# Vector-engine setup order: the mixing-weight split and value-weight centring move behind the layer-norm loop, with a semaphore of their own for the centring and a renumbered routing chain

A Trainium2 kernel in raw Bass, reviewed for correctness before it was run.

## The reference

~~~python
import numpy as np
import jax
import jax.numpy as jnp
def _softmax(x, axis=-1):
    return jax.nn.softmax(x, axis=axis)
def _gelu(x):
    return jax.nn.gelu(x, approximate=True)
def _silu(x):
    return jax.nn.silu(x)
def _sigmoid(x):
    return jax.nn.sigmoid(x)
def _layernorm(x, axis=-1, eps=1e-05):
    m = jnp.mean(x, axis=axis, keepdims=True)
    v = jnp.var(x, axis=axis, keepdims=True)
    return (x - m) / jnp.sqrt(v + eps)
def _scatter_add(tgt, idx, src, axis=0):
    return tgt.at[idx].add(src)
def _segment_sum(src, seg, n):
    return jax.ops.segment_sum(src, seg, n)
kernel_name = 'mk_prb_d1_jaxref_r4_582514'
def setup_inputs(seed: int=0):
    np.random.seed(seed)
    _w = jnp.asarray
    def _L0_attn_setup():
        import jax, jax.numpy as jnp
        import numpy as np
        HEAD = 64
        def wkv6(r, k, v, w, u):
            B, T, C = r.shape
            N = C // HEAD
            shp = lambda a: a.reshape(B, T, N, HEAD).transpose(1, 0, 2, 3)
            rT, kT, vT = (shp(r), shp(k), shp(v))
            dT = jnp.exp(shp(w))
            uu = u[None]
            def step(S, inp):
                rt, kt, vt, dt = inp
                kv = vt[..., :, None] * kt[..., None, :]
                yt = jnp.einsum('bnj,bnij->bni', rt, S + uu[..., None, :] * kv)
                S = S * dt[..., None, :] + kv
                return (S, yt)
            S0 = jnp.zeros((B, N, HEAD, HEAD), r.dtype)
            _, ys = jax.lax.scan(step, S0, (rT, kT, vT, dT))
            return ys.transpose(1, 0, 2, 3).reshape(B, T, C)
        key = jax.random.key(seed)
        B, T, C = (2, 256, 256)
        N = C // HEAD
        depth, layer_id = (24, 12)
        r01 = layer_id / (depth - 1)
        r1a0 = 1.0 - layer_id / depth
        ddd = np.arange(C, dtype=np.float64) / C
        miu_x = (1.0 - ddd ** (0.6 * r1a0 ** 0.9)).reshape(1, 1, C).astype(np.float32)
        lam = np.stack([1.0 - ddd ** (0.9 * r1a0), 1.0 - ddd ** (0.9 * r1a0) - 0.4 * r01, 1.0 - ddd ** (0.4 * r1a0) - 0.6 * r01, 1.0 - ddd ** (0.2 * r1a0), 1.0 - ddd ** (0.2 * r1a0)]).reshape(5, 1, 1, C).astype(np.float32)
        n = np.arange(C, dtype=np.float64)
        td_miu = (-6.0 + 5.5 * (n / (C - 1)) ** (0.85 + 1.0 * r01 ** 0.5)).reshape(1, 1, C).astype(np.float32)
        zigzag = ((n + 1) % 3 - 1) * 0.1
        u = (r01 * (2.5 - n / (C - 1)) + zigzag).reshape(N, HEAD).astype(np.float32)
        ks = jax.random.split(key, 12)
        unif = lambda k, shape, s: jax.random.uniform(k, shape, jnp.float32, -s, s)
        x = jax.random.normal(ks[0], (B, T, C), jnp.float32)
        return {'x': x, 'miu_x': jnp.asarray(miu_x), 'lam': jnp.asarray(lam), 'A': unif(ks[1], (C, 160), 0.01), 'Bp': unif(ks[2], (5, 32, C), 0.01), 'td_miu': jnp.asarray(td_miu), 'tdA': unif(ks[3], (C, 64), 0.01), 'tdB': unif(ks[4], (64, C), 0.01), 'u': jnp.asarray(u), 'Wk': unif(ks[5], (C, C), 0.05 / C ** 0.5), 'Wv': unif(ks[6], (C, C), 0.5 / C ** 0.5), 'Wr': unif(ks[7], (C, C), 0.5 / C ** 0.5), 'Wo': unif(ks[8], (C, C), 0.5 / C ** 0.5), 'Wg1': unif(ks[9], (C, 160), 0.01), 'Wg2': unif(ks[10], (160, C), 0.01), 'gamma': jnp.ones((C,), jnp.float32), 'beta': jnp.zeros((C,), jnp.float32)}
    _L0_attn_in = _L0_attn_setup()
    def _L0_ffn_setup():
        import jax, jax.numpy as jnp
        import numpy as np
        B, S, D, H, E = (4, 512, 256, 512, 8)
        key = jax.random.key(seed)
        ks = jax.random.split(key, 8)
        scale = 0.02
        return {'x': jax.random.normal(ks[0], (B, S, D), dtype=jnp.float32), 'Wr': jax.random.normal(ks[1], (D, E), dtype=jnp.float32) * scale, 'br': jnp.zeros((E,), dtype=jnp.float32), 'W1': jax.random.normal(ks[2], (E, D, H), dtype=jnp.float32) * scale, 'b1': jnp.zeros((E, H), dtype=jnp.float32), 'W2': jax.random.normal(ks[3], (E, H, D), dtype=jnp.float32) * scale, 'b2': jnp.zeros((E, D), dtype=jnp.float32)}
    _L0_ffn_in = _L0_ffn_setup()
    _d = {'L0_attn_x': _L0_attn_in['x'], 'L0_attn_miu_x': _L0_attn_in['miu_x'], 'L0_attn_lam': _L0_attn_in['lam'], 'L0_attn_A': _L0_attn_in['A'], 'L0_attn_Bp': _L0_attn_in['Bp'], 'L0_attn_td_miu': _L0_attn_in['td_miu'], 'L0_attn_tdA': _L0_attn_in['tdA'], 'L0_attn_tdB': _L0_attn_in['tdB'], 'L0_attn_u': _L0_attn_in['u'], 'L0_attn_Wk': _L0_attn_in['Wk'], 'L0_attn_Wv': _L0_attn_in['Wv'], 'L0_attn_Wr': _L0_attn_in['Wr'], 'L0_attn_Wo': _L0_attn_in['Wo'], 'L0_attn_Wg1': _L0_attn_in['Wg1'], 'L0_attn_Wg2': _L0_attn_in['Wg2'], 'L0_attn_gamma': _L0_attn_in['gamma'], 'L0_attn_beta': _L0_attn_in['beta'], 'L0_ffn_Wr': _L0_ffn_in['Wr'], 'L0_ffn_br': _L0_ffn_in['br'], 'L0_ffn_W1': _L0_ffn_in['W1'], 'L0_ffn_b1': _L0_ffn_in['b1'], 'L0_ffn_W2': _L0_ffn_in['W2'], 'L0_ffn_b2': _L0_ffn_in['b2']}
    _x0 = _d['L0_attn_x']
    _d['L0_attn_x'] = jax.random.normal(jax.random.fold_in(jax.random.key(seed), 1), (4, 1024, 256), dtype=_x0.dtype)
    del _x0
    return _d
def reference(L0_attn_x, L0_attn_miu_x, L0_attn_lam, L0_attn_A, L0_attn_Bp, L0_attn_td_miu, L0_attn_tdA, L0_attn_tdB, L0_attn_u, L0_attn_Wk, L0_attn_Wv, L0_attn_Wr, L0_attn_Wo, L0_attn_Wg1, L0_attn_Wg2, L0_attn_gamma, L0_attn_beta, L0_ffn_Wr, L0_ffn_br, L0_ffn_W1, L0_ffn_b1, L0_ffn_W2, L0_ffn_b2):
    def _L0_attn_ref(x, miu_x, lam, A, Bp, td_miu, tdA, tdB, u, Wk, Wv, Wr, Wo, Wg1, Wg2, gamma, beta):
        import jax, jax.numpy as jnp
        import numpy as np
        HEAD = 64
        def wkv6(r, k, v, w, u):
            B, T, C = r.shape
            N = C // HEAD
            shp = lambda a: a.reshape(B, T, N, HEAD).transpose(1, 0, 2, 3)
            rT, kT, vT = (shp(r), shp(k), shp(v))
            dT = jnp.exp(shp(w))
            uu = u[None]
            def step(S, inp):
                rt, kt, vt, dt = inp
                kv = vt[..., :, None] * kt[..., None, :]
                yt = jnp.einsum('bnj,bnij->bni', rt, S + uu[..., None, :] * kv)
                S = S * dt[..., None, :] + kv
                return (S, yt)
            S0 = jnp.zeros((B, N, HEAD, HEAD), r.dtype)
            _, ys = jax.lax.scan(step, S0, (rT, kT, vT, dT))
            return ys.transpose(1, 0, 2, 3).reshape(B, T, C)
        B, T, C = x.shape
        N = C // HEAD
        x_last = jnp.concatenate([jnp.zeros_like(x[:, :1]), x[:, :-1]], axis=1)
        b_a = x_last - x
        xx = x + b_a * miu_x
        h = jnp.tanh(xx @ A).reshape(5, B * T, 32)
        miu = jnp.einsum('smk,skc->smc', h, Bp).reshape(5, B, T, C) + lam
        x5 = x[None] + b_a[None] * miu
        w_in, k_in, v_in, r_in, g_in = (x5[0], x5[1], x5[2], x5[3], x5[4])
        w = td_miu + jnp.tanh(w_in @ tdA) @ tdB
        k = k_in @ Wk.T * jnp.exp(jnp.minimum(w, 0.0))
        v = v_in @ Wv.T
        r = r_in @ Wr.T
        g = jnp.tanh(g_in @ Wg1) @ Wg2
        y = wkv6(r, k, v, w, u)
        yh = y.reshape(B, T, N, HEAD)
        mean = yh.mean(-1, keepdims=True)
        var = yh.var(-1, keepdims=True)
        yn = (yh - mean) / jnp.sqrt(var + 1e-05 * N)
        yn = yn.reshape(B, T, C) * gamma + beta
        return yn * g @ Wo.T
    def _L0_ffn_ref(x, Wr, br, W1, b1, W2, b2):
        import jax, jax.numpy as jnp
        import numpy as np
        B, S, D, H, E = (4, 512, 256, 512, 8)
        d = x.shape[-1]
        tokens = x.reshape(-1, d)
        logits = tokens @ Wr + br
        probs = jax.nn.softmax(logits, axis=-1)
        expert = jnp.argmax(probs, axis=-1)
        max_prob = jnp.take_along_axis(probs, expert[:, None], axis=-1)
        h = jax.nn.relu(jnp.einsum('td,edh->teh', tokens, W1) + b1[None])
        y = jnp.einsum('teh,ehd->ted', h, W2) + b2[None]
        out = jnp.take_along_axis(y, expert[:, None, None], axis=1)[:, 0, :]
        return (out * max_prob).reshape(x.shape)
    x = L0_attn_x
    xn = _layernorm(x, axis=-1)
    x = x + _L0_attn_ref(xn, L0_attn_miu_x, L0_attn_lam, L0_attn_A, L0_attn_Bp, L0_attn_td_miu, L0_attn_tdA, L0_attn_tdB, L0_attn_u, L0_attn_Wk, L0_attn_Wv, L0_attn_Wr, L0_attn_Wo, L0_attn_Wg1, L0_attn_Wg2, L0_attn_gamma, L0_attn_beta) + _L0_ffn_ref(xn, L0_ffn_Wr, L0_ffn_br, L0_ffn_W1, L0_ffn_b1, L0_ffn_W2, L0_ffn_b2)
    return x
_drawn_inputs = setup_inputs
def setup_inputs(seed=0):
    import zlib
    import numpy as np
    out = dict(_drawn_inputs(seed))
    spreads = {'L0_attn_gamma': (1.0, 0.6),
     'L0_attn_beta': (0.0, 0.8),
     'L0_ffn_br': (0.0, 0.34),
     'L0_ffn_b1': (0.0, 0.8),
     'L0_ffn_b2': (0.0, 0.393)}
    factors = {'L0_attn_miu_x': 8.0,
     'L0_attn_lam': 8.0,
     'L0_attn_A': 8.0,
     'L0_attn_Bp': 8.0,
     'L0_attn_td_miu': 8.0,
     'L0_attn_tdA': 8.0,
     'L0_attn_tdB': 8.0,
     'L0_attn_u': 8.0,
     'L0_attn_Wk': 8.0,
     'L0_attn_Wv': 8.0,
     'L0_attn_Wr': 8.0,
     'L0_attn_Wo': 8.0,
     'L0_attn_Wg1': 8.0,
     'L0_attn_Wg2': 8.0,
     'L0_ffn_W1': 3.218}
    for name, (base, spread) in spreads.items():
        noise = np.random.default_rng([zlib.crc32(name.encode()), seed]).standard_normal(out[name].shape)
        drawn = base * np.exp(spread * noise) if base else spread * noise
        out[name] = jnp.asarray(drawn.astype(out[name].dtype))
    for name, factor in factors.items():
        out[name] = (out[name] * factor).astype(out[name].dtype)
    return out
~~~

## The kernel before

This version passed the check below.

Parts that the change does not touch are left out, as marked.

~~~python
from contextlib import ExitStack
import numpy as np
import concourse.bass as bass
from concourse import mybir
F32 = mybir.dt.float32
F32R = mybir.dt.float32r
I32 = mybir.dt.int32
U32 = mybir.dt.uint32
ALU = mybir.AluOpType
ACT = mybir.ActivationFunctionType
AX = mybir.AxisListType
P = 128
NB, T, C = 4, 1024, 256
TOK = NB * T
CC = C // P
HEAD = 64
H2 = P // HEAD
NT = TOK // P
NCH = T // P
HID, E = 512, 8
HC = HID // P
LORA, NS = 32, 5
GR = NS * LORA
TDR = 64
GROUPS = CC * H2
EPS_LN = 1e-5
EPS_GN = 1e-5 * GROUPS
LEAF = 64
LEVELS = [0, 1, 2, 4, 8, 16, 32]
UB = NB // 2
UN = UB * P
NU = 2 * NCH
FT = (TOK + E * (P - 1)) // P
EACH = [0 if h == 0 else 2 if h % 3 == 1 and h != 4 else 3 for h in range(NU - 2)]
FIRST = [sum(EACH[:h]) for h in range(NU - 1)]
LAST = list(range(FIRST[-1], FT))
MX, TDM, UU, LAM = [CC * n for n in range(4)]
NVEC = LAM + CC * NS
IDN, TRI, ONE = 0, P, 2 * P
SPARE = 3 * P
LOW = SPARE + 1
NCONST = LOW + 1
RANK8 = 0
TILE_AT = RANK8 + E * NT
TILE_NO = TILE_AT + E * NT
IOTA = TILE_NO + FT * (E - 1)
ROW = IOTA + P
NROUTE = ROW + NT
CODES = NS * TOK
COLS = CC * UN
CHUNK_TOT = sum(COLS // B for B in (1, 2, 4, 8, 16, 32, 64))
NLEV = len(LEVELS)
NPAIR = NLEV
WIDE = LEAF + LEAF // 2
LSTEP = 512 // (CC * UB)
NGROW = 7
NJ = 2 * NB
TC5 = NS * P
CSN, CRN = 64, 32
# ... lines 60 to 65 left out
def program(nc, io):
    with ExitStack() as ctx:
        def sb(name, shape, dt=F32):
            return ctx.enter_context(nc.sbuf_tensor(name, shape, dt))
# ... lines 70 to 72 left out
        b1c = sb("b1c", [P, E * HC])
        bst = sb("bst", [P, NS, C], F32R)
        tdA = sb("tdA", [P, CC, TDR])
        tdB = sb("tdB", [UB * TDR, C])
# ... lines 77 to 85 left out
        S = sb("S", [P, 2, UB * CC, P])
        slot = sb("slot", [P, NT], I32)
        place = sb("place", [P, 2, NT], I32)
        placef = sb("placef", [P, 2, NT])
        src_row = sb("src_row", [P, FT], I32)
        dst_row = sb("dst_row", [P, FT], I32)
        spare = sb("spare", [P, FT])
        of_row = sb("of_row", [P, FT, 2])
        prob = sb("prob", [P, NT])
        expert = sb("expert", [1, FT], I32)
        small = sb("small", [P, 96])
        cd = sb("cd", [P, 2, NS, UN])
        mix = sb("mix", [P, 3, CC, UB, P])
        ba = sb("ba", [P, CC, UB, P])
        R = sb("R", [P, 2, CC, UB, P])
        K = sb("K", [P, 2, CC, UB, P])
        D = sb("D", [P, 2, 2 * CC * UN])
        V = sb("V", [P, 2, UB, C])
# ... lines 104 to 106 left out
        AT = sb("AT", [P, 2, H2, CC, UB, P])
        AP_ = sb("AP_", [P, H2, CC, UB, LEAF])
# ... lines 109 to 120 left out
        gn2 = sb("gn2", [P, 2, UB * GROUPS])
        gv, gy = (gn2[:, n, :] for n in range(2))
        G2 = ctx.enter_context(nc.psum_tensor("G2", [P, 1024], F32))
        F2 = ctx.enter_context(nc.psum_tensor("F2", [P, 1024], F32))
        YB = ctx.enter_context(nc.psum_tensor("YB", [P, 1024], F32))
        G = [G2[:, 0:512], G2[:, 512:1024]]
        FA, FB = F2[:, 0:512], F2[:, 512:1024]
        LL = ctx.enter_context(nc.psum_tensor("LL", [P, 1024], F32))
        L = [LL[:, 0:512], LL[:, 512:1024]]
        pairs = LL[:, :].rearrange("p (g n) -> p g n", n=LSTEP)
        Y, BB = YB[:, 0:512], YB[:, 512:1024]
        xn_d = nc.dram_tensor("xn_d", [1 + TOK, C], F32, kind="Internal").ap()
        cd_d = nc.dram_tensor("cd_d", [2 * LORA, CODES], F32, kind="Internal").ap()
        s = {n: ctx.enter_context(nc.semaphore("s_" + n)) for n in (
            "cv cn c1 c2 w x0 x1 x2 x3 x4 x5 x6 x7 xk ck0 ck1 z_pool omx bn ag ve rs nm xna xnd tr tc sc lg xx hm h hi lo "
            "ls bst wvc ew1 ew2 "
            "step exp cnt slot att ohp inv back srow drow ex "
            "cr0 cr1 "
            "ba mm m x tA tw tB d km k vm v rm r gm tg th tx gx "
            "ru lev a gr big spread "
            "kT kt y sq S_dec sm S_new gg va gv gy yg ym yb z zt zc om o st0 st1 "
            "xs0 xs1 b20 b21 bp fxt fx fw fhm fh fym fy ys0 ys1 "
            "out").split()}
        def cvec(col, cc):
            return vec[:, col + cc:col + cc + 1]
        def flat(a):
            return a.rearrange("p b n -> p (b n)")
        def flat4(a):
            return a.rearrange("p c b n -> p (c b n)")
        def heads(a):
            return a.rearrange("p (g i) -> p g i", i=HEAD)
        def bcast(a, n):
            return a.rearrange("p (g o) -> p g o", o=1).broadcast_to([a.shape[0], a.shape[1], n])
        ident = con[:, IDN:IDN + P]
        tgh = con[:, TRI:TRI + UN]
        aT = AT[:, 0].rearrange("p h c b n -> p (h c b n)")
        aT1 = AT[:, 1].rearrange("p h c b n -> p (h c b n)")
        rout = aT1[:, 0:NROUTE]
        xall = w1[:, 0:NT * C].rearrange("p (n c) -> p n c", n=NT)
        xxb = [D[:, u, :].rearrange("p (c n) -> p c n", c=CC) for u in range(2)]
        at_row = w2[:, 0:NT * P].rearrange("p (t n) -> p t n", n=P)
        at_tile = w2[:, NT * P:NT * (P + 2 * FT)].rearrange("p (t f) -> p t f", f=2 * FT)
        xtok = w2[:, 0:NT * C].rearrange("p (n c) -> p n c", n=NT)
        codes_f = [t[:, :, :, :, :].rearrange("p u c b n -> p (u c b n)")[:, 0:TC5] for t in (R, K)]
        cdf = cd[:, :, :, :].rearrange("p u s n -> p (u s n)")
        codes_h = [cdf[:, 2 * u * TC5:(2 * u + 1) * TC5] for u in range(2)]
        codes_hl = [cdf[:, 2 * u * TC5:(2 * u + 2) * TC5].rearrange("p (x n) -> p x n", x=2) for u in range(2)]
        codes_l = [cdf[:, (2 * u + 1) * TC5:(2 * u + 2) * TC5] for u in range(2)]
        lgs = w1s[:, 0, :, :].rearrange("p k n -> p (k n)")[:, 0:NT * E]
        wA = tg[:, 0, 0:CC * GR].rearrange("p (c n) -> p c n", c=CC)
        wrt = w1s[:, 1, 0, 0:CC * E].rearrange("p (c n) -> p c n", c=CC)
# ... lines 172 to 199 left out
        USE = {n: i for i, n in enumerate(("m0", "m1", "tw", "m2", "d", "k", "m3", "v", "m4", "r", "tg"))}
# ... lines 201 to 204 left out
        def setup_done(eng):
# ... lines 206 to 209 left out
            eng.wait_ge(s["lo"], NJ)
            eng.wait_ge(s["ls"], 1)
        def tensor_program(pe):
            def ln_transpose(j):
                pe.wait_ge(s["xna"], j + 1)
                pe.wait_ge(s["xnd"], j + 1)
                if j == 0:
                    pe.wait_ge(s["cn"], 16)
                elif j > 1:
                    pe.wait_ge(s["sc"], j - 1)
                for cc in range(CC):
# ... lines 221 to 229 left out
                i1.then_inc(s["lg"])
            def ln_codes(j):
                pe.wait_ge(s["xx"], j + 1)
                if j == 0:
                    pe.wait_ge(s["c1"], 48)
                else:
                    pe.wait_ge(s["h"], j)
                for g in range(NS):
                    for cc in range(CC):
                        for t in range(4):
                            i1 = pe.matmul(YB[LORA * t:LORA * (t + 1), g * P:(g + 1) * P], wA[:, cc, LORA * g:LORA * (g + 1)],
                                           xxb[j % 2][:, cc, t * P:(t + 1) * P], start=(cc == 0), stop=(cc == 1), tile_position=(0, LORA * t))
                i1.then_inc(s["hm"])
            def counts():
                oh = flat(res[:, 0, :, :])[:, 256:512]
                pe.wait_ge(s["step"], 8)
                pe.matmul(L[1][:, 0:NT * E], con[:, TRI:TRI + P], oh, start=True, stop=True)
                pe.matmul(L[1][:, NT * E:2 * NT * E], con[:, ONE:ONE + P], oh, start=True, stop=True).then_inc(s["cnt"])
            def table(g):
                pe.wait_ge(s["att"], 3)
                pe.wait_ge(s["ohp"], g + 1)
                for t in range(8 * g, 8 * g + 8):
                    i1 = pe.matmul(Y[:, 0:2 * FT], at_row[:, t, :], at_tile[:, t, :], start=(t == 0), stop=(t == NT - 1))
                if g == 3:
                    i1.then_inc(s["inv"])
            def mixed(u, c, n):
                q = seq(u, c)
                if n == 0:
                    pe.wait_ge(s[f"cr{u}"], CRN * (c + 1))
                    if q:
                        pe.wait_ge(s["r"], q)
                    else:
                        pe.wait_ge(s["bst"], 1)
                        pe.wait_ge(s["sc"], NJ - 1)
                elif n == 1:
                    if q:
                        pe.wait_ge(s["tg"], q)
                elif n == 2:
                    pe.wait_ge(s["m"], nth(u, c, 1))
                elif n == 3:
                    pe.wait_ge(s["d"], q + 1)
                else:
                    pe.wait_ge(s["m"], nth(u, c, 3))
                bk = bank(u, c, f"m{n}")
                for cc in range(CC):
                    i1 = pe.matmul(bk[:, cc * UN:(cc + 1) * UN], bst[:, n, cc * P:(cc + 1) * P], cd[:, u, n, :].bitcast(F32R), start=True, stop=True)
                i1.then_inc(s["mm"])
            def decay_down(u, c):
# ... lines 278 to 286 left out
            def decay_up(u, c):
# ... lines 288 to 290 left out
                for cc in range(CC):
                    for h in range(H2):
                        for b in range(UB):
                            rows, at = slice(TDR * b, TDR * (b + 1)), slice(HEAD * h, HEAD * (h + 1))
                            i1 = pe.matmul(both(u, c)[at, b, cc * P:(cc + 1) * P], tdB[rows, cc * P + HEAD * h:cc * P + HEAD * (h + 1)], tw[rows, :],
                                           start=True, stop=True, tile_position=(TDR * b, HEAD * h))
                i1.then_inc(s["tB"])
            def project(u, c, name, w, n):
# ... lines 299 to 345 left out
            def level(u, c, li):
# ... lines 347 to 349 left out
                B = LEVELS[li]
# ... lines 351 to 439 left out
            def tokens(f):
                pe.wait_ge(s[f"xs{f % 2}"], 16 * (f // 2 + 1))
                if f == 0:
                    pe.wait_ge(s["ex"], 1)
                else:
                    pe.wait_ge(s["fh"], f)
# ... lines 446 to 458 left out
            def down(f):
                pe.wait_ge(s["fh"], f + 1)
                if f == 0:
                    pe.wait_ge(s["ew2"], 128)
                for k in range(HC):
                    i1 = pe.matmul(FB[:, 0:C], hsT[:, k, :], w2[:, bass.ds(number[f] * (HC * C) + k * C, C)], start=(k == 0), stop=(k == HC - 1))
# ... lines 465 to 517 left out
                    ln_logits(j - 1)
            pe.wait_ge(s["w"], 208)
            mixed(0, 0, 0)
            mixed(0, 0, 1)
            decay_down(0, 0)
            mixed(0, 0, 2)
            decay_up(0, 0)
            key(0, 0)
            mixed(0, 0, 3)
            counts()
            pe.wait_ge(s["wvc"], 1)
            value(0, 0)
            mixed(0, 0, 4)
            receptance(0, 0)
            setup_done(pe)
            pe.wait_ge(s["step"], 9)
            first_levels(0, 0)
            mixed(1, 0, 0)
            gate_down(0, 0)
            mixed(1, 0, 1)
            level(0, 0, 2)
            decay_down(1, 0)
            mixed(1, 0, 2)
            level(0, 0, 3)
            decay_up(1, 0)
            level(0, 0, 4)
            key(1, 0)
            mixed(1, 0, 3)
            level(0, 0, 5)
            value(1, 0)
            mixed(1, 0, 4)
# ... lines 549 to 587 left out
        def vector_program(dve):
            def moments(j):
# ... lines 590 to 600 left out
                dve.wait_ge(s["ag"], j + 1)
                dve.tensor_scalar(rs, mv[:, :, 1], EPS_LN, None, ALU.add).then_inc(s["ve"])
            def normalise(j):
                st, mv, rs, nm = moments_of(j)
                dve.wait_ge(s["rs"], j + 1)
                dve.scalar_tensor_tensor(nm, mv[:, :, 0], -1.0, rs, ALU.mult, ALU.mult).then_inc(s["nm"])
                for t in (2, 3):
                    i1 = dve.tensor_scalar(xtok[:, 4 * j + t, :], xall[:, 4 * j + t, :], mv[:, t, 0:1], rs[:, t:t + 1], ALU.subtract, ALU.mult)
                i1.then_inc(s["xnd"])
            def shifted(j):
                dve.wait_ge(s["tc"], j + 1)
                dve.wait_ge(s["sc"], j + 1)
                for cc in range(CC):
                    i1 = dve.scalar_tensor_tensor(xxb[j % 2][:, cc, :], xrow(j, 0)[:, cc, :], cvec(MX, cc), xxb[j % 2][:, cc, :], ALU.mult, ALU.add)
                i1.then_inc(s["xx"])
            def low_codes(j):
                dve.wait_ge(s["hi"], j + 1)
                if j > 1:
                    dve.wait_ge(s[f"ck{j % 2}"], CSN * (j // 2))
                dve.tensor_tensor(codes_l[j % 2].bitcast(F32R), codes_f[j % 2], codes_h[j % 2], ALU.subtract).then_inc(s["lo"])
            def logits():
                dve.wait_ge(s["lg"], NJ)
                dve.wait_ge(s["c1"], 48)
                dve.tensor_tensor(Lg, L[0][:, 0:NT * E].rearrange("p (t e) -> p t e", e=E),
                                  brr[:, :].rearrange("p (o e) -> p o e", o=1).broadcast_to([P, NT, E]), ALU.add).then_inc(s["ls"])
            def weights():
                dve.wait_ge(s["c2"], 80)
                dve.tensor_copy(bst[:, :, :], braw).then_inc(s["step"])
                dve.wait_ge(s["step"], 1)
                at = slice(2 * LORA, 4 * LORA)
                dve.tensor_tensor(bst[at, :, :], braw[at, :, :], bst[at, :, :].bitcast(F32), ALU.subtract).then_inc(s["bst"])
            def centred():
                mwv = small[:, 48:56]
                wv3 = wv[:, :, :].rearrange("p c (h i) -> p (c h) i", i=HEAD)
                dve.wait_ge(s["w"], 208)
                dve.tensor_reduce(mwv, wv3, AX.X, ALU.add).then_inc(s["step"])
                dve.wait_ge(s["step"], 2)
                dve.tensor_scalar(mwv, mwv, 1.0 / HEAD, None, ALU.mult).then_inc(s["step"])
                raw = sq[:, 0, :]
                dve.tensor_copy(wg2x[:, :], raw).then_inc(s["gx"])
                dve.wait_ge(s["gx"], 1)
                at = slice(2 * LORA, 4 * LORA)
                dve.tensor_tensor(wg2x[at, :], raw[at, :], wg2x[at, :].bitcast(F32), ALU.subtract).then_inc(s["gx"])
                dve.wait_ge(s["step"], 3)
                dve.tensor_tensor(wv3, wv3, bcast(mwv, HEAD), ALU.subtract).then_inc(s["wvc"])
            def area(n):
                return flat(res[:, n // 2, :, :])[:, 256 * (n % 2):256 * (n % 2) + 256].rearrange("p (t e) -> p t e", e=E)
            ex, oh, pre, tot = (area(n) for n in range(4))
            Lg = lgs.rearrange("p (t e) -> p t e", e=E)
            m1 = small[:, 0:NT]
            tl, en = small[:, 32:40], small[:, 40:48]
            rank8 = rout[:, RANK8:RANK8 + NT * E].rearrange("p (t e) -> p t e", e=E)
            def step(n, i1):
                i1.then_inc(s["step"])
                dve.wait_ge(s["step"], n)
            def less_maximum():
                dve.wait_ge(s["ls"], 1)
                step(4, dve.tensor_reduce(m1, Lg, AX.X, ALU.max))
                dve.tensor_tensor(ex, Lg, bcast(m1, E), ALU.subtract).then_inc(s["step"])
            def probabilities():
                dve.wait_ge(s["exp"], 1)
                step(6, dve.tensor_reduce(m1, ex, AX.X, ALU.add))
                dve.reciprocal(m1, m1).then_inc(s["step"])
            def largest():
                dve.wait_ge(s["step"], 7)
                dve.tensor_tensor(ex, ex, bcast(m1, E), ALU.mult).then_inc(s["ve"])
                dve.wait_ge(s["ve"], NJ + 1)
                dve.tensor_reduce(prob[:, :], ex, AX.X, ALU.max).then_inc(s["ve"])
                dve.wait_ge(s["ve"], NJ + 2)
                dve.tensor_tensor(oh, ex, bcast(prob[:, :], E), ALU.is_equal).then_inc(s["ve"])
                dve.wait_ge(s["ve"], NJ + 3)
                dve.wait_ge(s["c2"], 80)
                dve.tensor_tensor(oh, oh, rank8, ALU.mult).then_inc(s["ve"])
                dve.wait_ge(s["ve"], NJ + 4)
                dve.tensor_reduce(m1, oh, AX.X, ALU.max).then_inc(s["ve"])
                dve.wait_ge(s["ve"], NJ + 5)
                dve.tensor_tensor(oh, rank8, bcast(m1, E), ALU.is_equal).then_inc(s["step"])
            def totals_of_tiles():
                dve.wait_ge(s["step"], 9)
                for e in range(E):
                    i1 = dve.tensor_tensor_scan(ex[:, :, e], tot[:, :, e], tot[:, :, e], 0.0, ALU.add, ALU.bypass)
                step(10, i1)
            def tiles_of_experts():
                cnt = ex[:, NT - 1, :]
                cmp = lgs.rearrange("p (e j) -> p e j", e=E)
                tile_at = rout[:, TILE_AT:TILE_AT + E * NT].rearrange("p (e j) -> p e j", e=E)
                step(11, dve.tensor_tensor(cmp, bcast(cnt, NT), tile_at, ALU.is_gt))
                step(12, dve.tensor_reduce(tl, cmp, AX.X, ALU.add))
                step(13, dve.tensor_tensor_scan(en, tl, tl, 0.0, ALU.add, ALU.bypass))
                step(14, dve.tensor_tensor(tl, en, tl, ALU.subtract))
                step(15, dve.tensor_scalar(tl, tl, float(P), None, ALU.mult))
            def places():
                step(16, dve.tensor_tensor(pre, pre, ex, ALU.add))
                step(17, dve.tensor_tensor(pre, pre, tot, ALU.subtract))
                step(18, dve.tensor_tensor(pre, pre, tl.rearrange("p (o e) -> p o e", o=1).broadcast_to([P, NT, E]), ALU.add))
            def slots():
                step(19, dve.tensor_tensor(pre, pre, oh, ALU.mult))
                step(20, dve.tensor_reduce(m1, pre, AX.X, ALU.add))
                dve.tensor_copy(slot[:, :], m1).then_inc(s["slot"])
            def places_of_tiles():
                dve.wait_ge(s["slot"], 1)
                dve.tensor_scalar(place[:, 0, :], slot[:, :], 7, None, ALU.logical_shift_right).then_inc(s["slot"])
                dve.tensor_scalar(place[:, 1, :], slot[:, :], P - 1, None, ALU.bitwise_and).then_inc(s["slot"])
                dve.wait_ge(s["slot"], 3)
                dve.tensor_copy(placef[:, :, :], place[:, :, :]).then_inc(s["slot"])
                dve.wait_ge(s["slot"], 4)
                dve.wait_ge(s["xk"], 16 * (NJ + 1))
                dve.wait_ge(s["tr"], NJ)
                iota = rout[:, IOTA:IOTA + FT].rearrange("p (o f) -> p o f", o=1).broadcast_to([P, NT, FT])
                dve.tensor_tensor(at_tile[:, :, 0:FT], iota, bcast(placef[:, 0, :], FT), ALU.is_equal).then_inc(s["att"])
            def at_rows(g):
                iota = rout[:, IOTA:IOTA + P].rearrange("p (o n) -> p o n", o=1).broadcast_to([P, 8, P])
                dve.tensor_tensor(at_row[:, 8 * g:8 * g + 8, :], iota, bcast(placef[:, 1, 8 * g:8 * g + 8], P), ALU.is_equal).then_inc(s["ohp"])
            def table():
                dve.wait_ge(s["inv"], 1)
                dve.tensor_copy(of_row[:, :, :], Y[:, 0:2 * FT].rearrange("p (x f) -> p f x", x=2)).then_inc(s["back"])
            def rows_of_tiles():
                dve.wait_ge(s["back"], 1)
                dve.tensor_copy(src_row[:, :], of_row[:, :, 0]).then_inc(s["srow"])
                dve.scalar_tensor_tensor(spare[:, :], of_row[:, :, 0], 0.0, con[:, SPARE:SPARE + 1].broadcast_to([P, FT]), ALU.is_equal, ALU.mult).then_inc(s["drow"])
                dve.wait_ge(s["drow"], 1)
                dve.scalar_tensor_tensor(dst_row[:, :], of_row[:, :, 0], -1.0, spare[:, :], ALU.add, ALU.add).then_inc(s["drow"])
            def experts_of_tiles():
                tno = rout[0:1, TILE_NO:TILE_NO + FT * (E - 1)].rearrange("p (j e) -> p j e", e=E - 1)
                w2c = flat(res[0:1, 1, :, :])[:, 0:FT * (E - 1)].rearrange("p (j e) -> p j e", e=E - 1)
                ef = small[0:1, 0:FT]
                dve.wait_ge(s["slot"], 1)
                step(21, dve.tensor_tensor(w2c, tno, en[0:1, 0:E - 1].rearrange("p (o e) -> p o e", o=1).broadcast_to([1, FT, E - 1]), ALU.is_ge))
                step(22, dve.tensor_reduce(ef, w2c, AX.X, ALU.add))
                dve.tensor_copy(expert[:, :], ef).then_inc(s["ex"])
            def mixed(u, c, n):
                q = seq(u, c)
                dve.wait_ge(s["mm"], nth(u, c, n))
                dve.wait_ge(s["ba"], q + 1)
                if n == 0:
                    if q:
                        dve.wait_ge(s["rm"], q)
                elif n == 1:
                    if q:
                        dve.wait_ge(s["gm"], q)
                elif n == 2:
                    if q:
                        dve.wait_ge(s["vm"], q)
                elif n == 3:
                    dve.wait_ge(s["tA"], q + 1)
                else:
                    dve.wait_ge(s["km"], q + 1)
                bk = bank(u, c, f"m{n}")
                for cc in range(CC):
                    i1 = dve.scalar_tensor_tensor(
                        mixed_in(u, c, n, cc), bk[:, cc * UN:(cc + 1) * UN], cvec(LAM + CC * n, cc),
                        ba[:, cc, :, :].rearrange("p b n -> p (b n)"), ALU.add, ALU.mult)
                i1.then_inc(s["m"])
            def added(u, c, n):
                dve.wait_ge(s["m"], nth(u, c, n))
                buf = mixture(u, c, n)
                dve.tensor_tensor(buf, buf, xunit(u, c, 1), ALU.add).then_inc(s["x"])
            def key(u, c):
                q = seq(u, c)
                dve.wait_ge(s["km"], q + 1)
                dve.wait_ge(s["d"], q + 1)
                if q > 1:
                    dve.wait_ge(s["kT"], q - 1)
                dve.scalar_tensor_tensor(flat4(K[:, u]), D[:, u, 0:COLS], 1.0, bank(u, c, "k")[:, :], ALU.min, ALU.mult).then_inc(s["k"])
            def level(u, c, li):
                q = seq(u, c)
                dve.wait_ge(s["lev"], NPAIR * q + max(li, 1))
                if li:
                    dve.wait_ge(s["a"], NLEV * q + li)
                elif q:
                    dve.wait_ge(s["spread"], q)
                to = AP_[:, :, :, :, :].rearrange("p h c b n -> p (h c b) n")
                if li == 0:
                    m = msk[:, 0:1, :].broadcast_to([P, GROUPS * UB, LEAF])
                    dve.copy_predicated(to, m, pairs[:, :, 0:LEAF]).then_inc(s["a"])
                else:
                    B = LEVELS[li]
                    n = LEAF // (2 * B)
                    now = pairs[:, :, LEAF:WIDE] if li == 1 else pairs[:, :, 0:LEAF // 2]
                    to = to.rearrange("p g (n h t) -> p g n h t", h=2, t=B)[:, :, :, 1, :]
                    m = msk[:, li, 0:LEAF // 2].rearrange("p (o n t) -> p o n t", o=1, t=B).broadcast_to([P, GROUPS * UB, n, B])
                    dve.copy_predicated(to, m, now.rearrange("p g (n t) -> p g n t", t=B)).then_inc(s["a"])
            def grow(u, c, B, i):
# ... lines 784 to 797 left out
                dve.tensor_tensor(k2, k2, bcast(tt[:, :, 1], B), ALU.mult)
                dve.tensor_tensor(totals(u, 2 * B), tt[:, :, 0], tt[:, :, 1], ALU.mult).then_inc(s["gr"])
            def levels(u, c, *of):
                for li in of:
# ... lines 802 to 824 left out
            def variance(u, c):
                q = seq(u, c)
                dve.wait_ge(s["sq"], q + 1)
                dve.tensor_reduce(gv, heads(flat(sq)), AX.X, ALU.add).then_inc(s["va"])
                dve.wait_ge(s["va"], q + 1)
                dve.tensor_scalar(gv, gv, 1.0 / HEAD, EPS_GN, ALU.mult, ALU.add).then_inc(s["gv"])
            def normed(u, c):
                q = seq(u, c)
                dve.wait_ge(s["gy"], q + 1)
                if c < NCH - 1:
                    dve.wait_ge(s["sm"], q + 1)
                dve.tensor_tensor(heads(flat(yn)), heads(Y[:, :]), bcast(gy, HEAD), ALU.mult).then_inc(s["yg"])
            def affine(u, c):
                q = seq(u, c)
                dve.wait_ge(s["yg"], q + 1)
                dve.tensor_tensor(yn[:, :, :], yn[:, :, :], gab[:, 0:1, :].broadcast_to([P, UB, C]), ALU.mult).then_inc(s["ym"])
                dve.wait_ge(s["ym"], q + 1)
                dve.tensor_tensor(yn[:, :, :], yn[:, :, :], gab[:, 1:2, :].broadcast_to([P, UB, C]), ALU.add).then_inc(s["yb"])
            def gated(u, c):
                q = seq(u, c)
                dve.wait_ge(s["gg"], q + 1)
                dve.wait_ge(s["yb"], q + 1)
                dve.tensor_tensor(flat(z), flat(yn), BB[:, :], ALU.mult).then_inc(s["z"])
            def gate_terms(u, c):
                dve.wait_ge(s["th"], seq(u, c) + 1)
                rest = tg[:, u, UN:2 * UN]
                dve.scalar_tensor_tensor(tgx[:, u, :], tgh, con[:, LOW:LOW + 1], rest, ALU.mult, ALU.add).then_inc(s["tx"])
            def expert_out(f):
                dve.wait_ge(s["fym"], f + 1)
                dve.wait_ge(s["bp"], f + 1)
                if f > 1:
                    dve.wait_ge(s[f"ys{f % 2}"], 16 * (f // 2))
                dve.scalar_tensor_tensor(ys[:, f % 2, :], FB[:, 0:C], of_row[:, f, 1:2], b2t[:, f % 2, :], ALU.mult, ALU.add).then_inc(s["fy"])
            def half(h):
                u, c = h % 2, h // 2
# ... lines 860 to 895 left out
            dve.wait_ge(s["cv"], 16)
            dve.tensor_scalar(omx, vec[:, MX:MX + CC], -1.0, 1.0, ALU.mult, ALU.add).then_inc(s["omx"])
            moments(0)
            normalise(0)
            moments(1)
            for j in range(1, NJ):
                if j == 1:
                    normalise(1)
                if j + 1 < NJ:
                    moments(j + 1)
                if j > 1:
                    normalise(j)
                shifted(j - 1)
                if j > 1:
                    low_codes(j - 2)
                if j == 2:
                    weights()
                elif j == 4:
                    centred()
            shifted(NJ - 1)
            low_codes(NJ - 2)
            low_codes(NJ - 1)
            logits()
            less_maximum()
            probabilities()
            setup_done(dve)
            mixed(0, 0, 0)
            added(0, 0, 0)
            mixed(0, 0, 1)
            added(0, 0, 1)
            mixed(0, 0, 2)
            largest()
            added(0, 0, 2)
            key(0, 0)
            mixed(0, 0, 3)
            added(0, 0, 3)
            totals_of_tiles()
            tiles_of_experts()
            mixed(0, 0, 4)
            places()
            slots()
# ... lines 937 to 987 left out
        def scalar_program(act):
# ... lines 989 to 1005 left out
                act.wait_ge(s["hm"], j + 1)
                if j > 1:
                    act.wait_ge(s["lo"], j - 1)
                act.activation(codes_f[j % 2].rearrange("p (t g) -> p t g", g=NS), YB[:, 0:TC5].rearrange("p (g t) -> p t g", g=NS), ACT.Tanh).then_inc(s["h"])
                act.wait_ge(s["h"], j + 1)
                if j > 1:
                    act.wait_ge(s[f"ck{j % 2}"], CSN * (j // 2))
                act.activation(codes_h[j % 2].bitcast(F32R), codes_f[j % 2], ACT.Copy).then_inc(s["hi"])
            def counted():
                act.wait_ge(s["cnt"], 1)
                for n in range(2):
                    i1 = act.activation(flat(res[:, 1, :, :])[:, 256 * n:256 * (n + 1)], L[1][:, 256 * n:256 * (n + 1)], ACT.Copy)
                i1.then_inc(s["step"])
            def exponentials():
                ex = flat(res[:, 0, :, :])[:, 0:256]
                act.wait_ge(s["step"], 5)
                act.activation(ex, ex, ACT.Exp).then_inc(s["exp"])
            def decay_down(u, c):
                q = seq(u, c)
                act.wait_ge(s["tA"], q + 1)
                if q:
                    act.wait_ge(s["tB"], q)
                act.activation(tw[:, :], bank(u, c, "tw")[:, 0:P], ACT.Tanh).then_inc(s["tw"])
            def decay(u, c):
                q = seq(u, c)
                act.wait_ge(s["tB"], q + 1)
                if q > 1:
                    act.wait_ge(s["gr"], NGROW * (q - 2) + 1)
                for cc in range(CC):
                    i1 = act.activation(D[:, u, cc * UN:(cc + 1) * UN].rearrange("p (b n) -> p b n", b=UB), both(u, c)[:, :, cc * P:(cc + 1) * P],
                                        ACT.Exp, bias=cvec(TDM, cc))
# ... lines 1037 to 1108 left out
            def tokens(f):
# ... lines 1110 to 1113 left out
                number[f] = act.value_load(expert[0:1, f:f + 1], min_val=0, max_val=E - 1)
            def weights(f):
                if f:
                    act.wait_ge(s["fhm"], f)
                else:
                    act.wait_ge(s["ew1"], 144)
                    act.wait_ge(s["ex"], 1)
                n = act.value_load(expert[0:1, f:f + 1], min_val=0, max_val=E - 1)
                act.activation(w1s[:, :, :, :].rearrange("p c k n -> p (c k n)"), w1[:, bass.ds(n * (CC * HID), CC * HID)], ACT.Copy).then_inc(s["fw"])
# ... lines 1123 to 1189 left out
            counted()
            act.wait_ge(s["bst"], 1)
            value(0, 0)
            receptance(0, 0)
# ... lines 1194 to 1230 left out
        def gpsimd_program(pool):
            def inverse_deviation(j):
                rs = moments_of(j)[2]
                pool.wait_ge(s["ve"], j + 1)
                pool.tensor_tensor(rs, rs, mhalf[:, 0:1].broadcast_to([P, 4]), ALU.pow).then_inc(s["rs"])
            def difference(u, c):
                q = seq(u, c)
# ... lines 1238 to 1241 left out
                elif c == NCH // 2:
                    pool.wait_ge(s["tc"], NJ)
                pool.tensor_tensor(ba[:, :, :, :], xunit(u, c, 0), xunit(u, c, 1), ALU.subtract).then_inc(s["ba"])
            def deviation(u, c):
                pool.wait_ge(s["gv"], seq(u, c) + 1)
                pool.tensor_tensor(gy, gv, mhalf[:, 0:1].broadcast_to([P, UB * GROUPS]), ALU.pow).then_inc(s["gy"])
            def tokens(f):
                if f == 0:
# ... lines 1250 to 1258 left out
            def expert_rows(f):
# ... lines 1260 to 1263 left out
                pool.indirect_dma_start(io["out"], bass.IndirectOffsetOnAxis(dst_row[:, f:f + 1], 0), ys[:, f % 2, :], None,
                                        compute_op=ALU.add).then_inc(s[f"ys{f % 2}"], 16)
            def attention_rows(u, c):
                pool.wait_ge(s["o"], seq(u, c) + 1)
                after_last_sum(f"st{u}", 16 * (c + 1))
                pool.dma_start(ores[c, u, :, :, :], res[:, u, :, :], accum_op=ALU.add).then_inc(s[f"st{u}"], 16)
            def half(h):
                u, c = h % 2, h // 2
# ... lines 1272 to 1306 left out
            to = at_tile[:, :, 0:FT]
            pool.tensor_tensor(at_tile[:, :, FT:2 * FT], to, bcast(prob[:, :], FT), ALU.mult).then_inc(s["att"])
            pool.wait_ge(s["att"], 2)
            pool.tensor_tensor(to, to, bcast(rout[:, ROW:ROW + NT], FT), ALU.mult).then_inc(s["att"])
            difference(0, 1)
            deviation(0, 0)
            pool.wait_ge(s["ex"], 1)
            pool.memset(aT1, 0.0).then_inc(s["z_pool"])
            for h in range(NU - 2):
# ... lines 1316 to 1328 left out
        def sync_program(sp):
# ... lines 1330 to 1374 left out
            for j in range(NJ + 1):
# ... lines 1376 to 1381 left out
                if j > 6:
# ... lines 1383 to 1385 left out
                    codes(u, 0)
            sp.dma_start(b1c[:, :], io["b1c"]).then_inc(s["ew1"], 16)
            for e in range(E):
                sp.dma_start(w1[:, e * CC * HID:(e + 1) * CC * HID].rearrange("p (c n) -> p c n", c=CC),
                             io["W1"][e].rearrange("(c p) n -> p c n", p=P)).then_inc(s["ew1"], 16)
            codes(0, 1)
            sp.wait_ge(s["ex"], 1)
            bias(0)
            for k in range(NCH):
# ... lines 1395 to 1398 left out
            for e in range(E):
                sp.dma_start(w2[:, e * HC * C:(e + 1) * HC * C].rearrange("p (c n) -> p c n", c=HC),
                             io["W2"][e].rearrange("(c p) n -> p c n", p=P)).then_inc(s["ew2"], 16)
            for h in range(NU - 2):
                half(h)
# ... lines 1404 to 1408 left out
            for u in range(2):
                sp.wait_ge(s[f"ys{u}"], 16 * ((FT + 1 - u) // 2))
        tensor_program(nc.tensor)
        vector_program(nc.vector)
# ... lines 1413 to 1415 left out
def constants():
# ... lines 1417 to 1422 left out
    rout[:, RANK8:RANK8 + NT * E] = np.tile(E - np.arange(E), NT)
    rout[:, TILE_AT:TILE_AT + E * NT] = np.tile(P * np.arange(NT), E)
# ... lines 1425 to 1435 left out
def kernel(**inp):
# ... lines 1437 to 1453 left out
    io = {k: nc.dram_tensor(f"in_{k}", v.shape, mybir.dt.from_np(v.dtype), kind="ExternalInput").ap()
          for k, v in arrays.items()}
    io["out"] = nc.dram_tensor("out", (TOK + P, C), F32, kind="ExternalOutput").ap()
# ... lines 1457 to 1460 left out
~~~

## The change

The layer-norm loop feeds the tensor engine, so the change takes two weight-preparation jobs out of it. `weights()` now runs after the last `low_codes`, and `centred()` runs after `probabilities()`, shortly before its results are needed. `centred()` gets a semaphore `cst`, so its two internal increments no longer sit in the `step` chain of the routing. Every later `step` number on the vector, tensor and scalar engines drops by two.

~~~diff
--- before.py
+++ after.py
@@ -132,9 +132,9 @@
         xn_d = nc.dram_tensor("xn_d", [1 + TOK, C], F32, kind="Internal").ap()
         cd_d = nc.dram_tensor("cd_d", [2 * LORA, CODES], F32, kind="Internal").ap()
         s = {n: ctx.enter_context(nc.semaphore("s_" + n)) for n in (
             "cv cn c1 c2 w x0 x1 x2 x3 x4 x5 x6 x7 xk ck0 ck1 z_pool omx bn ag ve rs nm xna xnd tr tc sc lg xx hm h hi lo "
-            "ls bst wvc ew1 ew2 "
+            "ls bst cst wvc ew1 ew2 "
             "step exp cnt slot att ohp inv back srow drow ex "
             "cr0 cr1 "
             "ba mm m x tA tw tB d km k vm v rm r gm tg th tx gx "
             "ru lev a gr big spread "
@@ -241,9 +241,9 @@
                                            xxb[j % 2][:, cc, t * P:(t + 1) * P], start=(cc == 0), stop=(cc == 1), tile_position=(0, LORA * t))
                 i1.then_inc(s["hm"])
             def counts():
                 oh = flat(res[:, 0, :, :])[:, 256:512]
-                pe.wait_ge(s["step"], 8)
+                pe.wait_ge(s["step"], 6)
                 pe.matmul(L[1][:, 0:NT * E], con[:, TRI:TRI + P], oh, start=True, stop=True)
                 pe.matmul(L[1][:, NT * E:2 * NT * E], con[:, ONE:ONE + P], oh, start=True, stop=True).then_inc(s["cnt"])
             def table(g):
                 pe.wait_ge(s["att"], 3)
@@ -529,9 +529,9 @@
             value(0, 0)
             mixed(0, 0, 4)
             receptance(0, 0)
             setup_done(pe)
-            pe.wait_ge(s["step"], 9)
+            pe.wait_ge(s["step"], 7)
             first_levels(0, 0)
             mixed(1, 0, 0)
             gate_down(0, 0)
             mixed(1, 0, 1)
@@ -632,17 +632,17 @@
             def centred():
                 mwv = small[:, 48:56]
                 wv3 = wv[:, :, :].rearrange("p c (h i) -> p (c h) i", i=HEAD)
                 dve.wait_ge(s["w"], 208)
-                dve.tensor_reduce(mwv, wv3, AX.X, ALU.add).then_inc(s["step"])
-                dve.wait_ge(s["step"], 2)
-                dve.tensor_scalar(mwv, mwv, 1.0 / HEAD, None, ALU.mult).then_inc(s["step"])
+                dve.tensor_reduce(mwv, wv3, AX.X, ALU.add).then_inc(s["cst"])
+                dve.wait_ge(s["cst"], 1)
+                dve.tensor_scalar(mwv, mwv, 1.0 / HEAD, None, ALU.mult).then_inc(s["cst"])
                 raw = sq[:, 0, :]
                 dve.tensor_copy(wg2x[:, :], raw).then_inc(s["gx"])
                 dve.wait_ge(s["gx"], 1)
                 at = slice(2 * LORA, 4 * LORA)
                 dve.tensor_tensor(wg2x[at, :], raw[at, :], wg2x[at, :].bitcast(F32), ALU.subtract).then_inc(s["gx"])
-                dve.wait_ge(s["step"], 3)
+                dve.wait_ge(s["cst"], 2)
                 dve.tensor_tensor(wv3, wv3, bcast(mwv, HEAD), ALU.subtract).then_inc(s["wvc"])
             def area(n):
                 return flat(res[:, n // 2, :, :])[:, 256 * (n % 2):256 * (n % 2) + 256].rearrange("p (t e) -> p t e", e=E)
             ex, oh, pre, tot = (area(n) for n in range(4))
@@ -654,16 +654,16 @@
                 i1.then_inc(s["step"])
                 dve.wait_ge(s["step"], n)
             def less_maximum():
                 dve.wait_ge(s["ls"], 1)
-                step(4, dve.tensor_reduce(m1, Lg, AX.X, ALU.max))
+                step(2, dve.tensor_reduce(m1, Lg, AX.X, ALU.max))
                 dve.tensor_tensor(ex, Lg, bcast(m1, E), ALU.subtract).then_inc(s["step"])
             def probabilities():
                 dve.wait_ge(s["exp"], 1)
-                step(6, dve.tensor_reduce(m1, ex, AX.X, ALU.add))
+                step(4, dve.tensor_reduce(m1, ex, AX.X, ALU.add))
                 dve.reciprocal(m1, m1).then_inc(s["step"])
             def largest():
-                dve.wait_ge(s["step"], 7)
+                dve.wait_ge(s["step"], 5)
                 dve.tensor_tensor(ex, ex, bcast(m1, E), ALU.mult).then_inc(s["ve"])
                 dve.wait_ge(s["ve"], NJ + 1)
                 dve.tensor_reduce(prob[:, :], ex, AX.X, ALU.max).then_inc(s["ve"])
                 dve.wait_ge(s["ve"], NJ + 2)
@@ -675,28 +675,28 @@
                 dve.tensor_reduce(m1, oh, AX.X, ALU.max).then_inc(s["ve"])
                 dve.wait_ge(s["ve"], NJ + 5)
                 dve.tensor_tensor(oh, rank8, bcast(m1, E), ALU.is_equal).then_inc(s["step"])
             def totals_of_tiles():
-                dve.wait_ge(s["step"], 9)
+                dve.wait_ge(s["step"], 7)
                 for e in range(E):
                     i1 = dve.tensor_tensor_scan(ex[:, :, e], tot[:, :, e], tot[:, :, e], 0.0, ALU.add, ALU.bypass)
-                step(10, i1)
+                step(8, i1)
             def tiles_of_experts():
                 cnt = ex[:, NT - 1, :]
                 cmp = lgs.rearrange("p (e j) -> p e j", e=E)
                 tile_at = rout[:, TILE_AT:TILE_AT + E * NT].rearrange("p (e j) -> p e j", e=E)
-                step(11, dve.tensor_tensor(cmp, bcast(cnt, NT), tile_at, ALU.is_gt))
-                step(12, dve.tensor_reduce(tl, cmp, AX.X, ALU.add))
-                step(13, dve.tensor_tensor_scan(en, tl, tl, 0.0, ALU.add, ALU.bypass))
-                step(14, dve.tensor_tensor(tl, en, tl, ALU.subtract))
-                step(15, dve.tensor_scalar(tl, tl, float(P), None, ALU.mult))
+                step(9, dve.tensor_tensor(cmp, bcast(cnt, NT), tile_at, ALU.is_gt))
+                step(10, dve.tensor_reduce(tl, cmp, AX.X, ALU.add))
+                step(11, dve.tensor_tensor_scan(en, tl, tl, 0.0, ALU.add, ALU.bypass))
+                step(12, dve.tensor_tensor(tl, en, tl, ALU.subtract))
+                step(13, dve.tensor_scalar(tl, tl, float(P), None, ALU.mult))
             def places():
-                step(16, dve.tensor_tensor(pre, pre, ex, ALU.add))
-                step(17, dve.tensor_tensor(pre, pre, tot, ALU.subtract))
-                step(18, dve.tensor_tensor(pre, pre, tl.rearrange("p (o e) -> p o e", o=1).broadcast_to([P, NT, E]), ALU.add))
+                step(14, dve.tensor_tensor(pre, pre, ex, ALU.add))
+                step(15, dve.tensor_tensor(pre, pre, tot, ALU.subtract))
+                step(16, dve.tensor_tensor(pre, pre, tl.rearrange("p (o e) -> p o e", o=1).broadcast_to([P, NT, E]), ALU.add))
             def slots():
-                step(19, dve.tensor_tensor(pre, pre, oh, ALU.mult))
-                step(20, dve.tensor_reduce(m1, pre, AX.X, ALU.add))
+                step(17, dve.tensor_tensor(pre, pre, oh, ALU.mult))
+                step(18, dve.tensor_reduce(m1, pre, AX.X, ALU.add))
                 dve.tensor_copy(slot[:, :], m1).then_inc(s["slot"])
             def places_of_tiles():
                 dve.wait_ge(s["slot"], 1)
                 dve.tensor_scalar(place[:, 0, :], slot[:, :], 7, None, ALU.logical_shift_right).then_inc(s["slot"])
@@ -724,10 +724,10 @@
                 tno = rout[0:1, TILE_NO:TILE_NO + FT * (E - 1)].rearrange("p (j e) -> p j e", e=E - 1)
                 w2c = flat(res[0:1, 1, :, :])[:, 0:FT * (E - 1)].rearrange("p (j e) -> p j e", e=E - 1)
                 ef = small[0:1, 0:FT]
                 dve.wait_ge(s["slot"], 1)
-                step(21, dve.tensor_tensor(w2c, tno, en[0:1, 0:E - 1].rearrange("p (o e) -> p o e", o=1).broadcast_to([1, FT, E - 1]), ALU.is_ge))
-                step(22, dve.tensor_reduce(ef, w2c, AX.X, ALU.add))
+                step(19, dve.tensor_tensor(w2c, tno, en[0:1, 0:E - 1].rearrange("p (o e) -> p o e", o=1).broadcast_to([1, FT, E - 1]), ALU.is_ge))
+                step(20, dve.tensor_reduce(ef, w2c, AX.X, ALU.add))
                 dve.tensor_copy(expert[:, :], ef).then_inc(s["ex"])
             def mixed(u, c, n):
                 q = seq(u, c)
                 dve.wait_ge(s["mm"], nth(u, c, n))
@@ -907,18 +907,16 @@
                     normalise(j)
                 shifted(j - 1)
                 if j > 1:
                     low_codes(j - 2)
-                if j == 2:
-                    weights()
-                elif j == 4:
-                    centred()
             shifted(NJ - 1)
             low_codes(NJ - 2)
             low_codes(NJ - 1)
+            weights()
             logits()
             less_maximum()
             probabilities()
+            centred()
             setup_done(dve)
             mixed(0, 0, 0)
             added(0, 0, 0)
             mixed(0, 0, 1)
@@ -1017,9 +1015,9 @@
                     i1 = act.activation(flat(res[:, 1, :, :])[:, 256 * n:256 * (n + 1)], L[1][:, 256 * n:256 * (n + 1)], ACT.Copy)
                 i1.then_inc(s["step"])
             def exponentials():
                 ex = flat(res[:, 0, :, :])[:, 0:256]
-                act.wait_ge(s["step"], 5)
+                act.wait_ge(s["step"], 3)
                 act.activation(ex, ex, ACT.Exp).then_inc(s["exp"])
             def decay_down(u, c):
                 q = seq(u, c)
                 act.wait_ge(s["tA"], q + 1)
~~~

## The check

The check is the build for the chip, then a run in the instruction-level simulator with its race detector on. The run must end, and the outputs must be finite and agree with the reference within bounds. The ways it can end:

A. it passes
B. a data race: two accesses to the same memory (SBUF, PSUM or DRAM) that nothing orders, a PSUM bank conflict among them
C. a semaphore race: a wait that different increments can meet, or an increment or clear that is not ordered with a wait and can change what the wait sees
D. deadlock or hang: instructions wait on each other for ever, whether the build finds the cycle, the simulator stops, or the run times out
E. NaN or inf turns up in an output or on the way
F. wrong values: finite, but they differ from the reference by more than the check allows
G. a read of memory that was never written or still holds another tile's data, or an access out of bounds
H. the build refuses the kernel: no space, an operand or instruction that the hardware rules do not allow, or a check of the builder such as low-precision accumulation
I. the chip stops the program with an error

## The review, before the run

**The `step` chain.** This is the largest risk, because one stale number hangs the run or lets an engine through early. Counted in the new order:
- `weights()` gives 1, `less_maximum` gives 2 and 3, and `exponentials` on ScalarE waits for 3.
- `probabilities` gives 4 (`step(4, ...)`) and 5 (the reciprocal). `largest` waits for 5, and its final `is_equal` gives 6.
- `counts()` on TensorE waits for 6. `counted()` gives 7. `totals_of_tiles` and TensorE before `first_levels` both wait for 7.
- Then 8, 9 to 13, 14 to 16, 17 and 18, and finally 19 and 20 in `experts_of_tiles`.

Every displayed wait matches. Only VectorE and ScalarE increment `step`. ScalarE's one increment follows `cnt`, which follows `step` 6, and VectorE waits for 7 before adding again. No wait can be met by a different increment.

**`cst`.** It counts 1 after the reduce and 2 after the scale. The waits are `wait_ge(s["cst"], 1)` before the scale and `wait_ge(s["cst"], 2)` before the subtract. The Trainium skill's "VectorE: DVE Perf Modes" page says same-engine read-after-write needs such a wait, and both are kept. The semaphore list grows from 113 to 114 names, against the 256 on the core, of which some are reserved.

**Deadlock through `bst`.** TensorE waits for `bst` in `mixed(0, 0, 0)`, after its whole layer-norm loop. Before `weights()`, VectorE needs `hi` up to NJ, which depends on that loop and on ScalarE's loop, not on `bst`. ScalarE's displayed `wait_ge(s["bst"], 1)` comes after `counted()`. No cycle.

**Deadlock through `wvc`, `gx` and `exp`.** TensorE waits for `wvc` before `value(0, 0)`. VectorE's `centred()` comes earlier in its own order than `mixed(0, 0, 0)` and needs only `w` at 208, plus its own `cst` and `gx`. `probabilities()` needs `exp`, which needs `step` 3 and so `weights()` and `less_maximum()`. TensorE reaches `lg` = NJ before it blocks on `bst`.

**`counts()`.** It needs `step` 6 from `largest`, which follows `mixed(0, 0, 2)` on VectorE. TensorE issues that matmul before `counts()`. The relative order is unchanged.

**`bst`, `wv`, `wg2x`.** `bst` is rounded, waited on with `step` 1, then its low rows are rewritten and signalled. `wv` is rewritten in place and TensorE's `value(0, 0)` waits for `wvc`. `wg2x` keeps its two `gx` increments.

**`small`.** `mwv` is columns 48 to 55. `m1` is 0 to 31, `tl` 32 to 39, `en` 40 to 47, and `ef` 0 to 38 (FT = 39). `centred()` sitting between the reciprocal of `m1` and `largest` touches none of these. The reciprocal is still waited for through `step` 5.

**Staging buffers live longer.** The raw Wg2 stays in `sq[:, 0, :]` until after the loop. The activation side fills `sq` for `variance`, long after `mixed(0, 0, 0)`, which VectorE runs after `centred()`. `braw` must also survive to the end of the loop, and its definition is not displayed. It needs 5 × 256 = 1280 columns. `mix` (1536 columns) is large enough, and its first displayed writer is VectorE's own `mixed(0, 0, 0)`, behind `mm` and so behind `bst`. `R`, `K`, `D` and `cd` carry loop data in both versions. If `braw` lay in a part of `w2` that `xtok` fills late, the move would break it. No displayed wait suggests that. This is the place that deserves the least trust.

**PSUM.** The moved jobs touch no bank. `logits` still reads `L[0]` after `lg`, and `counts()` still writes `L[1]` behind `largest`.

**Numerics.** The operations and operands are the same, and only their position changes.

Chances: A 86%, B 5%, C 1%, D 4%, E 0.5%, F 2%, G 1%, H 0.3%, I 0.2%.

Forecast: A.

## The result

The version passed the check. It also gave the right result on a Trainium2 chip.

## Which parts matter

Each of these was run through the same check:

- the change without its part at lines 533 to 638 (from `pe.wait_ge(s["step"], 9)`) of the kernel before: failed with a data race ("RaceCondition: Single-core race (core 0) / READ(small) without proper synchronization with prior op WRITE(small) which is DVE instruction #129, but this READ is only synchronized with DVE instructions through #127. / Prior Instruction I-6392 : DVE TensorReduce wait:S[s_w]>=208 out=[dt.float32@small_set+48:[[96, 128], [1, 8]]] in=[dt.float32@wv_set:[[512, 128], [64, 8], [1, 64]]] op=AluOpType.add axis=AxisListType.X  update:S[s_step]++1")
- the change without its part at lines 644 to 665 (from `dve.wait_ge(s["step"], 3)`) of the kernel before: deadlocked ("DeadlockException: Deadlock detected! / simulate(): machine quiescent with 14 timeline(s) still parked — deadlock: /   core 0 I-11632: parked on SemWait { wait: SyncWait { sync_type: semaphore, id: 155, ant_name: Some("s_m"), wait_mode: sem_ge_imm, wait_value: Some(5), wait_reg: None }, receive_overhead_ns: 8 }")

## Why

**The chain is one count, renumbered as a whole.** In the new order `weights()` makes `step` 1. `less_maximum` makes 2 and 3, `probabilities` 4 and 5, and `largest` 6. `counted()` on ScalarE makes 7, after `cnt` and so after TensorE's wait for 6. VectorE adds 8 only after `dve.wait_ge(s["step"], 7)`. The displayed waits (1, 3, 5, 6, 7 and each `step(n, ...)`) name exactly these values.

**A stale number can hang the run.** One run left out the part holding `dve.wait_ge(s["step"], 3)`, the `step` numbers of `less_maximum` and `probabilities`, and the wait of `largest`. It deadlocked. In code order, VectorE runs `weights()` (`step` 1), `logits()`, then `less_maximum()`. There the reduce brings the count to 2 and the old `step(4, ...)` then waits for 4. The displayed increments beyond 2 all come later. `exponentials` and `counts()` wait for values that are never reached, and VectorE's own later increments stand behind its wait.

The message quotes a park on `s_m` at 5. In the displayed code `m` comes only from VectorE's `mixed`, which stands after `less_maximum()`. So the quoted waiter is downstream of VectorE; the first stuck wait is read from the code, not named by the message.

**The waits of `centred()` had to change because it moved.** After `probabilities()`, a wait on the absolute value `step` 2 is already met. The run without the part that holds TensorE's wait and the first three changed lines of `centred()` raced on `small`. The prior write is the `TensorReduce` from `wv`, with `S[s_step]++1`. The read of that write is synchronised only through VectorE instruction #127, while the write is #129.

This fits the code. `step(4, ...)` covers the `m1` reduce, the reciprocal follows, then the centring reduce, and nothing makes the scale wait for it. With `cst` starting at zero, `dve.wait_ge(s["cst"], 1)` and `dve.wait_ge(s["cst"], 2)` can be met only by the increments of `centred()` ahead of them.

A mixed version would have further trouble. The reduce in `centred()` would make `step` 6 before `largest` had written the one-hot, so the wait of `counts()` would no longer order it behind that write. The last subtract would also wait for a `cst` that nobody raises, and VectorE would stop there before TensorE could reach `counts()`, since TensorE's `mixed(0, 0, 2)` waits for `m`. The race came first; neither was run alone.

**TensorE's `pe.wait_ge(s["step"], 7)`** keeps `first_levels` behind `counted()`. The count result is in `L[1]`, half of `LL`, and `pairs` is a view of `LL`. A 6 there would not itself order ScalarE's read before later writes of `LL`. A leftover 9 would wait for `tiles_of_experts`. Neither was run alone.

**Consumers still wait.** TensorE waits for `bst` and `wvc` before the first use. The moved producers do not wait for anything those uses produce: `weights()` needs `c2` and its own `step` 1, and `centred()` needs `w`, `cst` and `gx`.

**Not settled.** The definition of `braw` and some other users of `sq` are in lines left out. The clean full run shows that the raw weights survive to their new place here, but not by which line. Whether the new order is faster is not shown.

## On a chip

The version gave the right result on a Trainium2 chip, so no difference from the simulator showed there. The race detector flagged a same-engine read without a sufficient wait in one of the runs above; the Trainium skill's "VectorE: DVE Perf Modes" page reports stale reads on silicon without a semaphore, and the code keeps those waits.

## The review in hindsight

The forecast was right. The deciding step was the full count of `step` in the new order, "Every displayed wait matches", together with the `cst` count "1 after the reduce and 2 after the scale". The two runs with a part left out failed in those two places: a stale `step` number hung, and a wait of `centred()` left on `step` raced.

The review has one real gap. It says that the `cst` waits are kept, but not why the old waits on `step` could not stay. At the new place the count is already at least 4, so `dve.wait_ge(s["step"], 2)` orders nothing. That is what makes a change of those waits necessary rather than tidy, whether by a semaphore of their own, as here, or by new numbers.

The doubt about `braw` was fairly stated as the least trusted place. The full run closed it, though no displayed line does.

## What to carry to other kernels

When a job that waits on absolute values of a shared semaphore moves later in an instruction stream, recount that semaphore from the start: its old waits may already be met and then order nothing. Give the moved job its own counter or new numbers. When increments leave a chain, lower every later wait on every engine together, because a wait left too high can block the engine whose own later increments it needs. In a deadlock report, a quoted park may be downstream; follow the awaited semaphore back to the engine that raises it.
